# Prologue of the DLRM tower: small-table lookups spread over idle PSUM banks, and the first tile's gathers paced by lookup progress

A Trainium2 kernel in raw Bass, reviewed for correctness before it was run.

## The reference

~~~python
import numpy as np
import jax
import jax.numpy as jnp
def _softmax(x, axis=-1):
    return jax.nn.softmax(x, axis=axis)
def _gelu(x):
    return jax.nn.gelu(x, approximate=True)
def _silu(x):
    return jax.nn.silu(x)
def _sigmoid(x):
    return jax.nn.sigmoid(x)
def _layernorm(x, axis=-1, eps=1e-05):
    m = jnp.mean(x, axis=axis, keepdims=True)
    v = jnp.var(x, axis=axis, keepdims=True)
    return (x - m) / jnp.sqrt(v + eps)
def _scatter_add(tgt, idx, src, axis=0):
    return tgt.at[idx].add(src)
def _segment_sum(src, seg, n):
    return jax.ops.segment_sum(src, seg, n)
kernel_name = 'mk_dlrm_tower_d1_rec_r8_5cd529'
def setup_inputs(seed: int=0):
    np.random.seed(seed)
    _w = jnp.asarray
    def _rec_inputs():
        import jax
        import jax.numpy as jnp
        _tk = jax.random.key(seed)
        ids = jnp.stack([jax.random.randint(jax.random.fold_in(_tk, 200 + f), (2048,), 0, v, jnp.int32) for f, v in enumerate([12500, 1250, 1250, 12500, 125000, 1250, 1250, 12500, 12500, 12500, 1000, 12500, 12500, 1000, 1250, 12500, 1250, 1000, 1250, 1000, 1250, 1000, 1250, 1000, 1000, 1250])], axis=1)
        tbl_0 = 0.05 * jax.random.normal(jax.random.fold_in(_tk, 500 + 0), (12500, 128), jnp.float32)
        tbl_1 = 0.05 * jax.random.normal(jax.random.fold_in(_tk, 500 + 1), (1250, 128), jnp.float32)
        tbl_2 = 0.05 * jax.random.normal(jax.random.fold_in(_tk, 500 + 2), (1250, 128), jnp.float32)
        tbl_3 = 0.05 * jax.random.normal(jax.random.fold_in(_tk, 500 + 3), (12500, 128), jnp.float32)
        tbl_4 = 0.05 * jax.random.normal(jax.random.fold_in(_tk, 500 + 4), (125000, 128), jnp.float32)
        tbl_5 = 0.05 * jax.random.normal(jax.random.fold_in(_tk, 500 + 5), (1250, 128), jnp.float32)
        tbl_6 = 0.05 * jax.random.normal(jax.random.fold_in(_tk, 500 + 6), (1250, 128), jnp.float32)
        tbl_7 = 0.05 * jax.random.normal(jax.random.fold_in(_tk, 500 + 7), (12500, 128), jnp.float32)
        tbl_8 = 0.05 * jax.random.normal(jax.random.fold_in(_tk, 500 + 8), (12500, 128), jnp.float32)
        tbl_9 = 0.05 * jax.random.normal(jax.random.fold_in(_tk, 500 + 9), (12500, 128), jnp.float32)
        tbl_10 = 0.05 * jax.random.normal(jax.random.fold_in(_tk, 500 + 10), (1000, 128), jnp.float32)
        tbl_11 = 0.05 * jax.random.normal(jax.random.fold_in(_tk, 500 + 11), (12500, 128), jnp.float32)
        tbl_12 = 0.05 * jax.random.normal(jax.random.fold_in(_tk, 500 + 12), (12500, 128), jnp.float32)
        tbl_13 = 0.05 * jax.random.normal(jax.random.fold_in(_tk, 500 + 13), (1000, 128), jnp.float32)
        tbl_14 = 0.05 * jax.random.normal(jax.random.fold_in(_tk, 500 + 14), (1250, 128), jnp.float32)
        tbl_15 = 0.05 * jax.random.normal(jax.random.fold_in(_tk, 500 + 15), (12500, 128), jnp.float32)
        tbl_16 = 0.05 * jax.random.normal(jax.random.fold_in(_tk, 500 + 16), (1250, 128), jnp.float32)
        tbl_17 = 0.05 * jax.random.normal(jax.random.fold_in(_tk, 500 + 17), (1000, 128), jnp.float32)
        tbl_18 = 0.05 * jax.random.normal(jax.random.fold_in(_tk, 500 + 18), (1250, 128), jnp.float32)
        tbl_19 = 0.05 * jax.random.normal(jax.random.fold_in(_tk, 500 + 19), (1000, 128), jnp.float32)
        tbl_20 = 0.05 * jax.random.normal(jax.random.fold_in(_tk, 500 + 20), (1250, 128), jnp.float32)
        tbl_21 = 0.05 * jax.random.normal(jax.random.fold_in(_tk, 500 + 21), (1000, 128), jnp.float32)
        tbl_22 = 0.05 * jax.random.normal(jax.random.fold_in(_tk, 500 + 22), (1250, 128), jnp.float32)
        tbl_23 = 0.05 * jax.random.normal(jax.random.fold_in(_tk, 500 + 23), (1000, 128), jnp.float32)
        tbl_24 = 0.05 * jax.random.normal(jax.random.fold_in(_tk, 500 + 24), (1000, 128), jnp.float32)
        tbl_25 = 0.05 * jax.random.normal(jax.random.fold_in(_tk, 500 + 25), (1250, 128), jnp.float32)
        _rk = jax.random.fold_in(_tk, 7)
        r_dense_features = -0.000520686 + 1.00062 * jax.random.normal(jax.random.fold_in(_rk, 101), (2048, 128), jnp.float32)
        W_top1 = 0.0405887 * jax.random.normal(jax.random.fold_in(_tk, 801), (607, 512), jnp.float32)
        W_top2 = 0.0441942 * jax.random.normal(jax.random.fold_in(_tk, 802), (512, 256), jnp.float32)
        W_top3 = 0.0625 * jax.random.normal(jax.random.fold_in(_tk, 803), (256, 1), jnp.float32)
        b_top1 = jnp.zeros((512,), jnp.float32)
        b_top2 = jnp.zeros((256,), jnp.float32)
        return (r_dense_features, ids, tbl_0, tbl_1, tbl_2, tbl_3, tbl_4, tbl_5, tbl_6, tbl_7, tbl_8, tbl_9, tbl_10, tbl_11, tbl_12, tbl_13, tbl_14, tbl_15, tbl_16, tbl_17, tbl_18, tbl_19, tbl_20, tbl_21, tbl_22, tbl_23, tbl_24, tbl_25, W_top1, b_top1, W_top2, b_top2, W_top3)
    r_dense_features, ids, tbl_0, tbl_1, tbl_2, tbl_3, tbl_4, tbl_5, tbl_6, tbl_7, tbl_8, tbl_9, tbl_10, tbl_11, tbl_12, tbl_13, tbl_14, tbl_15, tbl_16, tbl_17, tbl_18, tbl_19, tbl_20, tbl_21, tbl_22, tbl_23, tbl_24, tbl_25, W_top1, b_top1, W_top2, b_top2, W_top3 = _rec_inputs()
    def _L0_rec_setup():
        import jax, jax.numpy as jnp
        import numpy as np
        F = 26
        key = jax.random.key(seed)
        k1, k2 = jax.random.split(key)
        B, D = (2048, 128)
        dense_features = jax.random.normal(k1, (B, D), dtype=jnp.float32)
        sparse_features = jax.random.normal(k2, (B, F, D), dtype=jnp.float32)
        return {'dense_features': dense_features, 'sparse_features': sparse_features}
    _L0_rec_all = _L0_rec_setup()
    _L0_rec_in = {k: v for k, v in _L0_rec_all.items() if k in ()}
    del _L0_rec_all
    return {'r_dense_features': r_dense_features, 'ids': ids, 'tbl_0': tbl_0, 'tbl_1': tbl_1, 'tbl_2': tbl_2, 'tbl_3': tbl_3, 'tbl_4': tbl_4, 'tbl_5': tbl_5, 'tbl_6': tbl_6, 'tbl_7': tbl_7, 'tbl_8': tbl_8, 'tbl_9': tbl_9, 'tbl_10': tbl_10, 'tbl_11': tbl_11, 'tbl_12': tbl_12, 'tbl_13': tbl_13, 'tbl_14': tbl_14, 'tbl_15': tbl_15, 'tbl_16': tbl_16, 'tbl_17': tbl_17, 'tbl_18': tbl_18, 'tbl_19': tbl_19, 'tbl_20': tbl_20, 'tbl_21': tbl_21, 'tbl_22': tbl_22, 'tbl_23': tbl_23, 'tbl_24': tbl_24, 'tbl_25': tbl_25, 'W_top1': W_top1, 'b_top1': b_top1, 'W_top2': W_top2, 'b_top2': b_top2, 'W_top3': W_top3}
def reference(r_dense_features, ids, tbl_0, tbl_1, tbl_2, tbl_3, tbl_4, tbl_5, tbl_6, tbl_7, tbl_8, tbl_9, tbl_10, tbl_11, tbl_12, tbl_13, tbl_14, tbl_15, tbl_16, tbl_17, tbl_18, tbl_19, tbl_20, tbl_21, tbl_22, tbl_23, tbl_24, tbl_25, W_top1, b_top1, W_top2, b_top2, W_top3):
    import jax
    import jax.numpy as jnp
    def _L0_rec_ref(dense_features, sparse_features):
        import jax, jax.numpy as jnp
        import numpy as np
        F = 26
        B, D = dense_features.shape
        combined = jnp.concatenate((dense_features[:, None, :], sparse_features), axis=1)
        interactions = jnp.einsum('bfd,bgd->bfg', combined, combined)
        iu, ju = jnp.triu_indices(F + 1, k=1)
        interactions_flat = interactions[:, iu, ju]
        return jnp.concatenate((dense_features, interactions_flat), axis=1)
    e = jnp.stack([tbl_0[ids[:, 0]], tbl_1[ids[:, 1]], tbl_2[ids[:, 2]], tbl_3[ids[:, 3]], tbl_4[ids[:, 4]], tbl_5[ids[:, 5]], tbl_6[ids[:, 6]], tbl_7[ids[:, 7]], tbl_8[ids[:, 8]], tbl_9[ids[:, 9]], tbl_10[ids[:, 10]], tbl_11[ids[:, 11]], tbl_12[ids[:, 12]], tbl_13[ids[:, 13]], tbl_14[ids[:, 14]], tbl_15[ids[:, 15]], tbl_16[ids[:, 16]], tbl_17[ids[:, 17]], tbl_18[ids[:, 18]], tbl_19[ids[:, 19]], tbl_20[ids[:, 20]], tbl_21[ids[:, 21]], tbl_22[ids[:, 22]], tbl_23[ids[:, 23]], tbl_24[ids[:, 24]], tbl_25[ids[:, 25]]], axis=1)
    z = _L0_rec_ref(r_dense_features, e)
    z = z.reshape(z.shape[0], -1)
    h = jnp.concatenate([z, r_dense_features], axis=1)
    h = jnp.maximum(h @ W_top1 + b_top1, 0.0)
    h = jnp.maximum(h @ W_top2 + b_top2, 0.0)
    y = h @ W_top3
    return y
_drawn_inputs = setup_inputs
def setup_inputs(seed=0):
    import zlib
    import numpy as np
    out = dict(_drawn_inputs(seed))
    spreads = {'b_top1': (0.0, 0.1), 'b_top2': (0.0, 0.1)}
    factors = {}
    for name, (base, spread) in spreads.items():
        noise = np.random.default_rng([zlib.crc32(name.encode()), seed]).standard_normal(out[name].shape)
        drawn = base * np.exp(spread * noise) if base else spread * noise
        out[name] = jnp.asarray(drawn.astype(out[name].dtype))
    for name, factor in factors.items():
        out[name] = (out[name] * factor).astype(out[name].dtype)
    return out
~~~

## The kernel before

This version passed the check below.

~~~python
import numpy as np
import concourse.bass as bass
from concourse import mybir
from contextlib import ExitStack
F32 = mybir.dt.float32
F32R = mybir.dt.float32r
I32 = mybir.dt.int32
ALU = mybir.AluOpType
ACT = mybir.ActivationFunctionType
P = 128
D = 128
BATCH = 2048
TILES = BATCH // P
JT = 2
BLOCKS = TILES // JT
BS = JT * P
N_TABLES = 26
SMALL = (10, 13, 17, 19, 21, 23, 24)
LARGE = tuple(f for f in range(N_TABLES) if f not in SMALL)
ROWS = 1000
CP = 125
CH = ROWS // CP
NS, NG = len(SMALL), len(LARGE)
SLOTS = 1 + NS + NG
ORDER = (0,) + tuple(1 + f for f in SMALL) + tuple(1 + f for f in LARGE)
LOOKUPS = BLOCKS * NS
GS = 4
GROUPS = P // GS
BANK = 512
SEGS = 4
SEG_GROUPS = GROUPS // SEGS
BANK_GROUPS = 4
SEG_BANKS = SEG_GROUPS // BANK_GROUPS
W = P // GS
FT = P * W
FEAT_TILES = 4
TB = 4
CHUNK = tuple((g, min(TB, NG - g)) for g in range(0, NG, TB))
NC = len(CHUNK)
SLOTS_OF_ROWS = 6
TURNS_AT = ((0,), (1,), (2,), tuple(range(3, NC)))
PAIRS = SLOTS * (SLOTS - 1) // 2
DELTAS = PAIRS // SLOTS
XW = SLOTS + DELTAS
PC = 3
PR = PAIRS // PC
H1, H2 = 512, 256
N1, N2 = H1 // P, H2 // P
WANTED = 4
RAW = 4
DENSE = 4
def lookup_at(t, s):
    u = SEGS * (t % 2) + s
    return (t // 2 + 1) * NS + u if u < NS and t // 2 + 1 < BLOCKS else None
def arrivals(q):
    return sum(16 * CHUNK[i % NC][1] for i in range(q % SLOTS_OF_ROWS, q + 1, SLOTS_OF_ROWS))
def tower_program(nc, gather_ids, small_ids, dense_cols, dense_rows, small_tables, large_tables,
                  w_pairs, w_dense, w_dense2, w2, w3, b1, b2, y):
    ctx = ExitStack()
    with ctx:
        def sb(name, shape, dt=F32):
            return ctx.enter_context(nc.sbuf_tensor(name, shape, dt))
        def sem(name):
            return ctx.enter_context(nc.semaphore(name))
        rows = sb("rows", [P, SLOTS_OF_ROWS, TB * D])
        feats = sb("feats", [P, FEAT_TILES * FT])
        onehot = [sb(f"onehot{i}", [CP, CH, BS], F32R) for i in range(2)]
        table_hi = sb("table_hi", [CP, NS, CH * D], F32R)
        table_lo = sb("table_lo", [CP, NS, CH * D], F32R)
        wanted = [sb(f"wanted{i}", [P, BS], I32) for i in range(WANTED)]
        row_no_i = sb("row_no_i", [CP, CH], I32)
        row_no = sb("row_no", [CP, CH])
        one = sb("one", [CP, 1])
        ids = sb("ids", [P, TILES, NG], I32)
        ident = sb("ident", [P, P])
        diag = [sb(f"diag{i}", [P, GROUPS * SLOTS]) for i in range(2)]
        table = sb("table", [P, W * XW])
        pairs = sb("pairs", [P, PAIRS])
        pairs_t = sb("pairs_t", [PR, PC * P])
        dense = [sb(f"dense{i}", [P, P]) for i in range(DENSE)]
        w1_sb = sb("w1_sb", [P, (PC + 1) * H1])
        w_add = sb("w_add", [P, H1])
        w2_sb = sb("w2_sb", [P, N1 * H2])
        w3_sb = sb("w3_sb", [P, N2])
        b1_sb = sb("b1_sb", [P, N1])
        b2_sb = sb("b2_sb", [P, N2])
        h1 = sb("h1", [P, N1 * P])
        h2 = sb("h2", [P, N2 * P])
        y_sb = sb("y_sb", [1, 2 * P])
        turn = [ctx.enter_context(nc.psum_tensor(f"turn{i}", [P, BANK], F32)) for i in range(2)]
        prod = [ctx.enter_context(nc.psum_tensor(f"prod{i}", [P, SEG_BANKS * BANK], F32)) for i in range(2)]
        look = ctx.enter_context(nc.psum_tensor("look", [P, BANK], F32))
        mlp = ctx.enter_context(nc.psum_tensor("mlp", [P, BANK], F32))
        ids_first_in = sem("ids_first_in")
        ids_rest_in = sem("ids_rest_in")
        gathered = [sem(f"gathered{i}") for i in range(SLOTS_OF_ROWS)]
        wanted_in = [sem(f"wanted_in{i}") for i in range(WANTED)]
        raw_in = [sem(f"raw_in{i}") for i in range(RAW)]
        dense_in = [sem(f"dense_in{i}") for i in range(DENSE)]
        w_dense_in = sem("w_dense_in")
        w_in = sem("w_in")
        w1_ready = sem("w1_ready")
        ident_zero = sem("ident_zero")
        ident_ready = sem("ident_ready")
        row_no_made = sem("row_no_made")
        one_made = sem("one_made")
        row_no_ready = sem("row_no_ready")
        pads_ready = sem("pads_ready")
        hi_ready = sem("hi_ready")
        lo_ready = sem("lo_ready")
        onehot_ready = sem("onehot_ready")
        look_full = sem("look_full")
        look_read = sem("look_read")
        turn_full = sem("turn_full")
        turn_read = sem("turn_read")
        dense_placed = sem("dense_placed")
        prod_full = sem("prod_full")
        prod_read = sem("prod_read")
        table_made = sem("table_made")
        table_wrapped = sem("table_wrapped")
        pairs_made = sem("pairs_made")
        pairs_turned = sem("pairs_turned")
        pairs_t_ready = sem("pairs_t_ready")
        l1_full = sem("l1_full")
        h1_ready = sem("h1_ready")
        l2_full = sem("l2_full")
        h2_ready = sem("h2_ready")
        l3_full = sem("l3_full")
        y_ready = sem("y_ready")
        y_stored = [sem(f"y_stored{i}") for i in range(2)]
        tail_l1_full = sem("tail_l1_full")
        tail_h1_ready = [sem(f"tail_h1_ready{i}") for i in range(2)]
        tail_l2_full = sem("tail_l2_full")
        tail_h2_ready = [sem(f"tail_h2_ready{i}") for i in range(2)]
        def slots_of(t):
            return feats[:, t % FEAT_TILES * FT:(t % FEAT_TILES + 1) * FT].rearrange("d (b w) -> d w b", w=W)
        def raw_table(k):
            at = (2 + k % RAW // 2) * FT + k % 2 * CH * D
            return feats[0:CP, at:at + CH * D]
        def tail_bank(n):
            return prod[n // SEG_BANKS][:, (n % SEG_BANKS) * BANK:(n % SEG_BANKS) * BANK + P]
        block = ctx.enter_context(nc.Block())
        @block.sync
        def _(sp):
            def load_wanted(v):
                if v >= WANTED:
                    sp.wait_ge(onehot_ready, v - WANTED + 1)
                sp.dma_start(wanted[v % WANTED][:, :],
                             small_ids[v // NS:v // NS + 1, v % NS, :].broadcast_to([P, BS]))\
                    .then_inc(wanted_in[v % WANTED], 16)
            def load_table(k):
                if k >= RAW:
                    sp.wait_ge(lo_ready, k - RAW + 1)
                else:
                    sp.wait_ge(pads_ready, k // 2 + 1)
                src = small_tables[k].rearrange("(p c) d -> p (c d)", c=CH)
                for a, b in ((0, 112), (112, CP)):
                    sp.dma_start(raw_table(k)[a:b, :], src[a:b, :]).then_inc(raw_in[k % RAW], 16)
            def load_dense(t):
                if t >= DENSE:
                    sp.wait_ge(l1_full, t - DENSE + 1)
                sp.dma_start(dense[t % DENSE][:, :], dense_rows[t]).then_inc(dense_in[t % DENSE], 16)
            def store_result(t):
                sp.wait_ge(y_ready, t + 1)
                sp.dma_start(y[t:t + 1, :], y_sb[:, (t % 2) * P:(t % 2 + 1) * P]).then_inc(y_stored[t % 2], 16)
            for k in range(RAW):
                load_wanted(k)
                load_table(k)
            load_dense(0)
            sp.dma_start(w1_sb[:, PC * H1:], w_dense).then_inc(w_dense_in, 16)
            sp.dma_start(w_add[:, :], w_dense2).then_inc(w_dense_in, 16)
            for k in range(RAW, NS):
                load_wanted(k)
                load_table(k)
            for v in range(NS, NS + WANTED - 1):
                load_wanted(v)
            load_dense(1)
            sp.dma_start(w1_sb[0:PR, 0:PC * H1].rearrange("p (c n) -> p c n", c=PC),
                         w_pairs.rearrange("c p n -> p c n")).then_inc(w_in, 16)
            sp.dma_start(w2_sb[:, :].rearrange("p (c n) -> p c n", c=N1),
                         w2.rearrange("(c p) n -> p c n", c=N1)).then_inc(w_in, 16)
            sp.dma_start(w3_sb[:, :], w3).then_inc(w_in, 16)
            sp.dma_start(b1_sb[:, :], b1).then_inc(w_in, 16)
            sp.dma_start(b2_sb[:, :], b2).then_inc(w_in, 16)
            for t in range(TILES):
                for s in range(SEGS):
                    v = lookup_at(t, s)
                    if v is not None and v + WANTED - 1 < LOOKUPS:
                        load_wanted(v + WANTED - 1)
                    if s == 1 and t + 2 < TILES:
                        load_dense(t + 2)
                    if s == 1 and t >= 2:
                        store_result(t - 2)
            store_result(TILES - 2)
            store_result(TILES - 1)
            for i in range(2):
                sp.wait_ge(y_stored[i], 16 * TILES // 2)
        @block.gpsimd
        def _(gp):
            gp.iota(row_no_i[:, :], pattern=[[1, CH]], base=0, channel_multiplier=CH).then_inc(row_no_made, 1)
            gp.memset(ident[:, :], 0.0).then_inc(ident_zero, 1)
            gp.wait_ge(ident_zero, 1)
            gp.affine_select(out=ident[:, :], in_=ident[:, :], compare_op=ALU.not_equal, fill=1.0,
                             base=0, pattern=[[-1, P]], channel_multiplier=1).then_inc(ident_ready, 1)
            gp.wait_ge(ids_first_in, 16)
            for t in range(TILES):
                if t == 1:
                    gp.wait_ge(ids_rest_in, 16)
                for k, (g, m) in enumerate(CHUNK):
                    q = NC * t + k
                    if q >= SLOTS_OF_ROWS:
                        gp.wait_ge(turn_full, q - SLOTS_OF_ROWS + 1)
                    for f in range(m):
                        gp.indirect_dma_start(rows[:, q % SLOTS_OF_ROWS, f * D:(f + 1) * D], None, large_tables[g + f],
                                              bass.IndirectOffsetOnAxis(ap=ids[:, t, g + f:g + f + 1], axis=0))\
                            .then_inc(gathered[q % SLOTS_OF_ROWS], 16)
        @block.scalar
        def _(act):
            def round_table(k):
                act.wait_ge(raw_in[k % RAW], 32 * (k // RAW + 1))
                nc.scalar.activation(table_hi[:, k, :], raw_table(k), ACT.Copy).then_inc(hi_ready, 1)
            def empty_lookup(v):
                act.wait_ge(look_full, v + 1)
                at = v // NS % 2 * JT * FT
                nc.scalar.activation(feats[:, at:at + JT * FT].rearrange("d (b w) -> d w b", w=W)[:, 1 + v % NS, :],
                                     look[:, 0:BS], ACT.Copy)\
                    .then_inc(look_read, 1)
            def empty_turn(t, k):
                q, (g, m) = NC * t + k, CHUNK[k]
                act.wait_ge(turn_full, q + 1)
                nc.scalar.activation(slots_of(t)[:, 1 + NS + g:1 + NS + g + m, :],
                                     turn[q % 2][:, 0:m * P].rearrange("d (f b) -> d f b", f=m), ACT.Copy)\
                    .then_inc(turn_read, 1)
            def place_dense(t):
                act.wait_ge(dense_in[t % DENSE], 16 * (t // DENSE + 1))
                nc.scalar.activation(slots_of(t)[:, 0, :].rearrange("d (n s) -> d n s", s=GS),
                                     dense[t % DENSE][:, :].rearrange("d (s n) -> d n s", s=GS), ACT.Copy)\
                    .then_inc(dense_placed, 1)
            def read_products(t, s):
                act.wait_ge(prod_full, SEGS * t + s + 1)
                if s == 0 and t >= 2:
                    act.wait_ge(table_made, t - 1)
                for i in range(GS):
                    last = nc.scalar.activation(
                        diag[t % 2][W * i:W * (i + 1), s * SEG_GROUPS * SLOTS:(s + 1) * SEG_GROUPS * SLOTS],
                        prod_part(prod[s % 2], i), ACT.Copy)
                last.then_inc(prod_read, 1)
            def copy_pairs(t, bank=mlp):
                act.wait_ge(pairs_turned, t + 1)
                nc.scalar.activation(pairs_t[:, :], bank[0:PR, 0:PC * P], ACT.Copy).then_inc(pairs_t_ready, 1)
            def copy_result(t):
                act.wait_ge(l3_full, t + 1)
                if t >= 2:
                    act.wait_ge(y_stored[t % 2], 16 * (t // 2))
                nc.scalar.activation(y_sb[:, (t % 2) * P:(t % 2 + 1) * P], mlp[0:1, 0:P], ACT.Copy).then_inc(y_ready, 1)
            act.dma_start(ids[:, 0, :], gather_ids[0]).then_inc(ids_first_in, 16)
            act.dma_start(ids[:, 1:, :], gather_ids[1:].rearrange("t p n -> p t n")).then_inc(ids_rest_in, 16)
            act.wait_ge(one_made, 1)
            nc.scalar.activation(y_sb[0:1, 0:1], one[0:1, :], ACT.Relu)
            round_table(0)
            place_dense(0)
            for k in range(NS):
                if k + 1 < NS:
                    round_table(k + 1)
                empty_lookup(k)
                if 1 <= k <= NC:
                    empty_turn(0, k - 1)
            for t in range(TILES):
                for s in range(SEGS):
                    read_products(t, s)
                    if s == 0 and t >= 2:
                        copy_result(t - 2)
                    if t + 1 < TILES:
                        for k in TURNS_AT[s]:
                            empty_turn(t + 1, k)
                        if s == 1:
                            place_dense(t + 1)
                    if (v := lookup_at(t, s)) is not None:
                        empty_lookup(v)
                    if s == 1 and t >= 1:
                        copy_pairs(t - 1)
            copy_result(TILES - 2)
            copy_pairs(TILES - 1, look)
            for n in range(0, N1, 2):
                act.wait_ge(tail_l1_full, n + 1)
                nc.scalar.activation(h1[:, n * P:(n + 1) * P], tail_bank(n), ACT.Relu, bias=b1_sb[:, n:n + 1])\
                    .then_inc(tail_h1_ready[0], 1)
            act.wait_ge(tail_l2_full, 1)
            nc.scalar.activation(h2[:, 0:P], turn[0][:, 0:P], ACT.Relu, bias=b2_sb[:, 0:1])\
                .then_inc(tail_h2_ready[0], 1)
            copy_result(TILES - 1)
        @block.vector
        def _(dve):
            def one_hot(v):
                dve.wait_ge(wanted_in[v % WANTED], 16 * (v // WANTED + 1))
                if v >= 2:
                    dve.wait_ge(look_full, v - 1)
                for c in range(CH):
                    made = nc.vector.tensor_scalar(onehot[v % 2][:, c, :], wanted[v % WANTED][0:CP, :],
                                                   row_no[:, c:c + 1], None, ALU.is_equal)
                made.then_inc(onehot_ready, 1)
            def make_table(t):
                dve.wait_ge(prod_read, SEGS * (t + 1))
                if t:
                    dve.wait_ge(pairs_made, t)
                by_row = table[:, :].rearrange("p (i x) -> p i x", x=XW)
                nc.vector.transpose(by_row[:, :, 0:SLOTS].rearrange("p i j -> p j i"),
                                    diag[t % 2][:, :].rearrange("p (n j) -> p j n", j=SLOTS)).then_inc(table_made, 1)
                dve.wait_ge(table_made, t + 1)
                wrapped = slice(SLOTS - DELTAS, SLOTS)
                nc.vector.tensor_copy(by_row[:, wrapped, SLOTS:XW], by_row[:, wrapped, 0:DELTAS])\
                    .then_inc(table_wrapped, 1)
                dve.wait_ge(table_wrapped, t + 1)
                if t:
                    dve.wait_ge(pairs_turned, t)
                after = bass.AP(tensor=table[:, :].tensor, offset=1, ap=[[W * XW, P], [XW + 1, SLOTS], [1, DELTAS]])
                nc.vector.tensor_copy(pairs[:, :].rearrange("p (i k) -> p i k", k=DELTAS), after)\
                    .then_inc(pairs_made, 1)
            def finish(out, bank, bias, n):
                return nc.vector.tensor_scalar(out[:, n * P:(n + 1) * P], bank, bias[:, n:n + 1], 0.0, ALU.add, ALU.max)
            def finish_first_layer(t):
                dve.wait_ge(l1_full, t + 1)
                for n in range(N1):
                    last = finish(h1, mlp[:, n * P:(n + 1) * P], b1_sb, n)
                last.then_inc(h1_ready, 1)
            def finish_second_layer(t):
                dve.wait_ge(l2_full, t + 1)
                for n in range(N2):
                    last = finish(h2, mlp[:, n * P:(n + 1) * P], b2_sb, n)
                last.then_inc(h2_ready, 1)
            for i in range(2, FEAT_TILES):
                nc.vector.memset(slots_of(i)[:, SLOTS:W, :], 0.0).then_inc(pads_ready, 1)
            nc.vector.memset(one[:, :], 1.0).then_inc(one_made, 1)
            for i in range(2):
                nc.vector.memset(slots_of(i)[:, SLOTS:W, :], 0.0).then_inc(pads_ready, 1)
            dve.wait_ge(row_no_made, 1)
            nc.vector.tensor_copy(row_no[:, :], row_no_i[:, :]).then_inc(row_no_ready, 1)
            dve.wait_ge(row_no_ready, 1)
            for k in range(NS):
                one_hot(k)
                dve.wait_ge(hi_ready, k + 1)
                nc.vector.tensor_tensor(table_lo[:, k, :], raw_table(k), table_hi[:, k, :].bitcast(F32),
                                        ALU.subtract).then_inc(lo_ready, 1)
            one_hot(NS)
            dve.wait_ge(w_dense_in, 32)
            nc.vector.tensor_tensor(w1_sb[:, PC * H1:], w1_sb[:, PC * H1:], w_add[:, :], ALU.add).then_inc(w1_ready, 1)
            for t in range(TILES):
                for s in range(SEGS):
                    v = lookup_at(t, s)
                    if v is not None and v + 1 < LOOKUPS:
                        one_hot(v + 1)
                    if s == 0 and t >= 1:
                        make_table(t - 1)
                        if t == 1:
                            dve.wait_ge(w_in, 5 * 16)
                    if s == 2 and t >= 1:
                        finish_first_layer(t - 1)
                    if s == 3 and t >= 1:
                        finish_second_layer(t - 1)
            make_table(TILES - 1)
            for n in range(1, N1, 2):
                dve.wait_ge(tail_l1_full, n + 1)
                finish(h1, tail_bank(n), b1_sb, n).then_inc(tail_h1_ready[1], 1)
            dve.wait_ge(tail_l2_full, 2)
            finish(h2, turn[1][:, 0:P], b2_sb, 1).then_inc(tail_h2_ready[1], 1)
        @block.tensor
        def _(pe):
            def look_up(v):
                k = v % NS
                if v < NS:
                    pe.wait_ge(hi_ready, k + 1)
                    pe.wait_ge(lo_ready, k + 1)
                pe.wait_ge(onehot_ready, v + 1)
                if v:
                    pe.wait_ge(look_read, v)
                for c in range(CH):
                    for part in (table_hi, table_lo):
                        last = nc.tensor.matmul(look[:, 0:BS], part[:, k, c * D:(c + 1) * D], onehot[v % 2][:, c, :],
                                                start=(c == 0 and part is table_hi),
                                                stop=(c == CH - 1 and part is table_lo))
                last.then_inc(look_full, 1)
            def turn_rows(t, k):
                q, (g, m) = NC * t + k, CHUNK[k]
                pe.wait_ge(gathered[q % SLOTS_OF_ROWS], arrivals(q))
                if q >= 2:
                    pe.wait_ge(turn_read, q - 1)
                for f in range(m):
                    last = nc.tensor.transpose(turn[q % 2][:, f * P:(f + 1) * P],
                                               rows[:, q % SLOTS_OF_ROWS, f * D:(f + 1) * D], ident[:, :])
                last.then_inc(turn_full, 1)
            def products(t, s):
                m = SEGS * t + s
                if s == 0:
                    pe.wait_ge(turn_read, NC * (t + 1))
                    pe.wait_ge(look_read, NS * (t // 2 + 1))
                    pe.wait_ge(dense_placed, t + 1)
                if m >= 2:
                    pe.wait_ge(prod_read, m - 1)
                for g in range(SEG_GROUPS):
                    at = t % FEAT_TILES * FT + (s * SEG_GROUPS + g) * P
                    own = feats[:, at:at + P]
                    to = (g // BANK_GROUPS) * BANK + (g % BANK_GROUPS) * GS * SLOTS
                    last = nc.tensor.matmul(prod[s % 2][:, to:to + GS * SLOTS], own,
                                            own.rearrange("d (s w) -> d s w", w=W)[:, :, 0:SLOTS],
                                            start=True, stop=True)
                last.then_inc(prod_full, 1)
            def turn_pairs(t, bank=mlp):
                pe.wait_ge(pairs_made, t + 1)
                if t and bank is mlp:
                    pe.wait_ge(y_ready, t)
                for c in range(PC):
                    last = nc.tensor.transpose(bank[0:PR, c * P:(c + 1) * P], pairs[:, c * PR:(c + 1) * PR], ident[:, :])
                last.then_inc(pairs_turned, 1)
            def first_layer(t):
                pe.wait_ge(pairs_t_ready, t + 1)
                pe.wait_ge(dense_in[t % DENSE], 16 * (t // DENSE + 1))
                for n in range(N1):
                    for c in range(PC):
                        nc.tensor.matmul(mlp[:, n * P:(n + 1) * P], w1_sb[0:PR, c * H1 + n * P:c * H1 + (n + 1) * P],
                                         pairs_t[:, c * P:(c + 1) * P], start=(c == 0), stop=False)
                    last = nc.tensor.matmul(mlp[:, n * P:(n + 1) * P],
                                            w1_sb[:, PC * H1 + n * P:PC * H1 + (n + 1) * P],
                                            dense[t % DENSE][:, :], start=False, stop=True)
                last.then_inc(l1_full, 1)
            def second_layer(t):
                pe.wait_ge(h1_ready, t + 1)
                for n in range(N2):
                    for c in range(N1):
                        last = nc.tensor.matmul(mlp[:, n * P:(n + 1) * P],
                                                w2_sb[:, c * H2 + n * P:c * H2 + (n + 1) * P],
                                                h1[:, c * P:(c + 1) * P], start=(c == 0), stop=(c == N1 - 1))
                last.then_inc(l2_full, 1)
            def third_layer(t):
                pe.wait_ge(h2_ready, t + 1)
                for c in range(N2):
                    last = nc.tensor.matmul(mlp[0:1, 0:P], w3_sb[:, c:c + 1], h2[:, c * P:(c + 1) * P],
                                            start=(c == 0), stop=(c == N2 - 1))
                last.then_inc(l3_full, 1)
            pe.wait_ge(ident_ready, 1)
            pe.wait_ge(pads_ready, FEAT_TILES)
            for k in range(NS):
                look_up(k)
                if 1 <= k <= NC:
                    turn_rows(0, k - 1)
            for t in range(TILES):
                for s in range(SEGS):
                    products(t, s)
                    if s == 0 and t >= 2:
                        third_layer(t - 2)
                    if t + 1 < TILES:
                        for k in TURNS_AT[s]:
                            turn_rows(t + 1, k)
                    if (v := lookup_at(t, s)) is not None:
                        look_up(v)
                    if t == 1 and s == 1:
                        pe.wait_ge(w1_ready, 1)
                        pe.wait_ge(w_in, 5 * 16)
                    if s == 1 and t >= 1:
                        turn_pairs(t - 1)
                    if s == 2 and t >= 1:
                        first_layer(t - 1)
                    if s == 3 and t >= 1:
                        second_layer(t - 1)
            third_layer(TILES - 2)
            last_dense = dense[(TILES - 1) % DENSE]
            pe.wait_ge(dense_in[(TILES - 1) % DENSE], 16 * TILES // DENSE)
            pe.wait_ge(prod_read, SEGS * TILES)
            for n in range(N1):
                nc.tensor.matmul(tail_bank(n), w1_sb[:, PC * H1 + n * P:PC * H1 + (n + 1) * P], last_dense[:, :],
                                 start=True, stop=False)
            turn_pairs(TILES - 1, look)
            pe.wait_ge(pairs_t_ready, TILES)
            for n in range(N1):
                for c in range(PC):
                    last = nc.tensor.matmul(tail_bank(n), w1_sb[0:PR, c * H1 + n * P:c * H1 + (n + 1) * P],
                                            pairs_t[:, c * P:(c + 1) * P], start=False, stop=(c == PC - 1))
                last.then_inc(tail_l1_full, 1)
            for n in range(N2):
                for c in range(N1):
                    pe.wait_ge(tail_h1_ready[c % 2], c // 2 + 1)
                    last = nc.tensor.matmul(turn[n][:, 0:P], w2_sb[:, c * H2 + n * P:c * H2 + (n + 1) * P],
                                            h1[:, c * P:(c + 1) * P], start=(c == 0), stop=(c == N1 - 1))
                last.then_inc(tail_l2_full, 1)
            pe.wait_ge(y_ready, TILES - 1)
            for c in range(N2):
                pe.wait_ge(tail_h2_ready[c], 1)
                last = nc.tensor.matmul(mlp[0:1, 0:P], w3_sb[:, c:c + 1], h2[:, c * P:(c + 1) * P],
                                        start=(c == 0), stop=(c == N2 - 1))
            last.then_inc(l3_full, 1)
def prod_part(buf, i):
    return buf[W * i:W * (i + 1), :].rearrange("p (k r) -> p k r", k=SEG_BANKS)[:, :, 0:BANK_GROUPS * GS * SLOTS]\
        .rearrange("p k (g r) -> p k g r", g=BANK_GROUPS)[:, :, :, i * SLOTS:(i + 1) * SLOTS]
def kernel(**inputs):
    import concourse.bacc as bacc
    from concourse import mybir as _mybir
    from concourse.bass_utils import run_bass_kernel_spmd
    arr = {k: np.ascontiguousarray(v) for k, v in inputs.items()}
    ids, x, w1 = arr["ids"], arr["r_dense_features"], arr["W_top1"]
    by_column = ids.reshape(TILES, GS, GROUPS, N_TABLES).transpose(0, 2, 1, 3).reshape(TILES, P, N_TABLES)
    x_column = x.reshape(TILES, GS, GROUPS, D).transpose(0, 2, 1, 3).reshape(BLOCKS, BS, D)
    first = np.arange(SLOTS).repeat(DELTAS)
    second = (first + np.tile(np.arange(1, DELTAS + 1), SLOTS)) % SLOTS
    a, c = np.array(ORDER)[first], np.array(ORDER)[second]
    lo, hi = np.minimum(a, c), np.maximum(a, c)
    pair_row = D + lo * SLOTS - lo * (lo + 1) // 2 + hi - lo - 1
    feeds = {
        "gather_ids": by_column[:, :, list(LARGE)],
        "small_ids": by_column.reshape(BLOCKS, BS, N_TABLES)[:, :, list(SMALL)].transpose(0, 2, 1),
        "dense_cols": x_column.transpose(0, 2, 1),
        "dense_rows": x.reshape(TILES, P, D).transpose(0, 2, 1),
        **{f"tbl_{f}": arr[f"tbl_{f}"] for f in range(N_TABLES)},
        "w_pairs": w1[pair_row].reshape(PC, PR, H1),
        "w_dense": w1[:D],
        "w_dense2": w1[D + PAIRS:],
        "w2": arr["W_top2"],
        "w3": arr["W_top3"].reshape(N2, P).T,
        "b1": arr["b_top1"].reshape(N1, P).T,
        "b2": arr["b_top2"].reshape(N2, P).T,
    }
    feeds = {f"in_{k}": np.ascontiguousarray(v) for k, v in feeds.items()}
    nc = bacc.Bacc("TRN2", target_bir_lowering=False, num_devices=1)
    ap = {k: nc.dram_tensor(k, v.shape, _mybir.dt.from_np(v.dtype), kind="ExternalInput").ap()
          for k, v in feeds.items()}
    y = nc.dram_tensor("out_y", (TILES, P), F32, kind="ExternalOutput").ap()
    tower_program(nc, ap["in_gather_ids"], ap["in_small_ids"], ap["in_dense_cols"], ap["in_dense_rows"],
                  [ap[f"in_tbl_{f}"] for f in SMALL], [ap[f"in_tbl_{f}"] for f in LARGE],
                  ap["in_w_pairs"], ap["in_w_dense"], ap["in_w_dense2"], ap["in_w2"], ap["in_w3"],
                  ap["in_b1"], ap["in_b2"], y)
    r = run_bass_kernel_spmd(nc, [feeds], core_ids=[0])
    return r.results[0]["out_y"].reshape(BATCH, 1)
~~~

## The change

In the prologue the seven one-hot lookups shared the single `look` bank, so each waited for ScalarE to empty the one before it. The change gives lookups 1 to 5 the `mlp` bank and the four `prod` banks, which are idle until the first products, so TensorE can run ahead of ScalarE. It also holds back the later gather chunks of tile 0 with `LOOKUPS_BEFORE`, so that their DMA traffic does not compete with the table loads that feed the lookups.

~~~diff
--- before.py
+++ after.py
@@ -45,8 +45,9 @@
 PC = 3
 PR = PAIRS // PC
 H1, H2 = 512, 256
 N1, N2 = H1 // P, H2 // P
+LOOKUPS_BEFORE = {2: 4, 3: 6, 4: 7}
 WANTED = 4
 RAW = 4
 DENSE = 4
 def lookup_at(t, s):
@@ -138,8 +139,14 @@
             at = (2 + k % RAW // 2) * FT + k % 2 * CH * D
             return feats[0:CP, at:at + CH * D]
         def tail_bank(n):
             return prod[n // SEG_BANKS][:, (n % SEG_BANKS) * BANK:(n % SEG_BANKS) * BANK + P]
+        def look_bank(v):
+            if v in (0, NS - 1) or v >= NS:
+                return look
+            if v == 1:
+                return mlp
+            return prod[(v - 2) // SEG_BANKS][:, (v - 2) % SEG_BANKS * BANK:((v - 2) % SEG_BANKS + 1) * BANK]
         block = ctx.enter_context(nc.Block())
         @block.sync
         def _(sp):
             def load_wanted(v):
@@ -207,8 +214,10 @@
                 if t == 1:
                     gp.wait_ge(ids_rest_in, 16)
                 for k, (g, m) in enumerate(CHUNK):
                     q = NC * t + k
+                    if t == 0 and k in LOOKUPS_BEFORE:
+                        gp.wait_ge(look_full, LOOKUPS_BEFORE[k])
                     if q >= SLOTS_OF_ROWS:
                         gp.wait_ge(turn_full, q - SLOTS_OF_ROWS + 1)
                     for f in range(m):
                         gp.indirect_dma_start(rows[:, q % SLOTS_OF_ROWS, f * D:(f + 1) * D], None, large_tables[g + f],
@@ -222,9 +231,9 @@
             def empty_lookup(v):
                 act.wait_ge(look_full, v + 1)
                 at = v // NS % 2 * JT * FT
                 nc.scalar.activation(feats[:, at:at + JT * FT].rearrange("d (b w) -> d w b", w=W)[:, 1 + v % NS, :],
-                                     look[:, 0:BS], ACT.Copy)\
+                                     look_bank(v)[:, 0:BS], ACT.Copy)\
                     .then_inc(look_read, 1)
             def empty_turn(t, k):
                 q, (g, m) = NC * t + k, CHUNK[k]
                 act.wait_ge(turn_full, q + 1)
@@ -370,13 +379,15 @@
                 if v < NS:
                     pe.wait_ge(hi_ready, k + 1)
                     pe.wait_ge(lo_ready, k + 1)
                 pe.wait_ge(onehot_ready, v + 1)
-                if v:
+                if v == NS - 1:
+                    pe.wait_ge(look_read, 1)
+                elif v >= NS:
                     pe.wait_ge(look_read, v)
                 for c in range(CH):
                     for part in (table_hi, table_lo):
-                        last = nc.tensor.matmul(look[:, 0:BS], part[:, k, c * D:(c + 1) * D], onehot[v % 2][:, c, :],
+                        last = nc.tensor.matmul(look_bank(v)[:, 0:BS], part[:, k, c * D:(c + 1) * D], onehot[v % 2][:, c, :],
                                                 start=(c == 0 and part is table_hi),
                                                 stop=(c == CH - 1 and part is table_lo))
                 last.then_inc(look_full, 1)
             def turn_rows(t, k):
~~~

## The check

The check is the build for the chip, then a run in the instruction-level simulator with its race detector on. The run must end, and the outputs must be finite and agree with the reference within bounds. The ways it can end:

A. it passes
B. a data race: two accesses to the same memory (SBUF, PSUM or DRAM) that nothing orders, a PSUM bank conflict among them
C. a semaphore race: a wait that different increments can meet, or an increment or clear that is not ordered with a wait and can change what the wait sees
D. deadlock or hang: instructions wait on each other for ever, whether the build finds the cycle, the simulator stops, or the run times out
E. NaN or inf turns up in an output or on the way
F. wrong values: finite, but they differ from the reference by more than the check allows
G. a read of memory that was never written or still holds another tile's data, or an access out of bounds
H. the build refuses the kernel: no space, an operand or instruction that the hardware rules do not allow, or a check of the builder such as low-precision accumulation
I. the chip stops the program with an error

## The review, before the run

**PSUM reuse.** `look_bank` maps v=0 to `look`, v=1 to `mlp`, v=2..5 to the four `prod` banks, and v=6 and later to `look`.
- Lookups 1 to 5 are each the first use of their bank, so they need no read wait.
- Lookup 6 overwrites lookup 0, covered by `pe.wait_ge(look_read, 1)`. ScalarE alone increments `look_read`, in order, so 1 means lookup 0 was copied out.
- For v>=7, `pe.wait_ge(look_read, v)` is the old rule.
- `products(0, 0)` first waits `look_read >= NS * 1 = 7`, so all four `prod` banks are drained before products write them.
- `mlp` is next written by `turn_pairs(0)`, later in TensorE order than that wait.
- Each ScalarE copy waits `look_full >= v + 1` and uses the same `look_bank(v)`.
- The Trainium skill's PSUM page asks for ordering by bank and quadrant. Every reused bank has it.

**Shapes.** Each target is `[:, 0:256]` fp32, 1 KiB inside one 2 KiB bank. The `start` and `stop` flags are unchanged, with one accumulation group per bank.

**One-hot buffers.** `one_hot(v)` waits `look_full >= v - 1`, which is lookup v-2, the last user of `onehot[v % 2]`. This still holds with TensorE running ahead.

**Feature columns.** In the prologue (lookups 0 to 6) `empty_lookup` writes tiles 0 and 1, while raw tables sit in tiles 2 and 3. There is no overlap between these.

**The new gpsimd waits.** This place deserves the least trust: `gp.wait_ge(look_full, LOOKUPS_BEFORE[k])` with `{2: 4, 3: 6, 4: 7}`. These waits must fit the unchanged TensorE prologue:

`for k in range(NS): look_up(k); if 1 <= k <= NC: turn_rows(0, k - 1)`

Chunk c is therefore transposed right after `look_up(c + 1)`, when `look_full` can be at most c+2. `turn_rows` first waits `gathered[q % SLOTS_OF_ROWS] >= arrivals(q)`, which needs gpsimd to have issued that chunk.
- Chunks 0 and 1 have no new wait. They are safe.
- Chunk 2 needs `look_full >= 4`. Lookups 0 to 3 come before `turn_rows(0, 2)`, so this is met exactly.
- Chunk 3 needs `look_full >= 6`, so `look_up(5)` must finish. TensorE reaches `turn_rows(0, 3)` straight after `look_up(4)`, with `look_full` at 5.
- Chunk 4 needs 7, but `turn_rows(0, 4)` comes after `look_up(5)`, at 6. It has the same fault.

At chunk 3, TensorE waits for `gathered[3] >= arrivals(3) = 64`. Only the four DMAs of q=3 can supply that before q=9.

Gpsimd stands in front of those DMAs waiting for a sixth `look_full` increment, and only TensorE makes it, after the transposes it is blocked on. Neither wait can ever be met. The TensorE page of the Trainium skill says that matmuls keep program order and only weight loads are pulled ahead, so `look_up(5)` cannot slip past the transposes.

The other engines pile up behind this:
- ScalarE stops in `empty_turn(0, 3)` on `turn_full >= 4`.
- VectorE stops in `one_hot(7)` on `look_full >= 6`.
- SP stops on `onehot_ready >= 8` for `load_wanted(11)`.

No timing avoids it, because the cycle is in the program orders. The largest values this order allows are 4, 5 and 6 for chunks 2, 3 and 4.

**Anything earlier.** Before the stall only lookups 0 to 4 and chunks 0 to 2 run. All are ordered by the waits above, and `rows` slots 0 to 2 are first uses. Each of `look_full` and `look_read` has one in-order producer, so no threshold is ambiguous. The numerics are untouched.

Chances: A 2%, B 1%, C 1%, D 94%, E 0%, F 0%, G 1%, H 1%, I 0%.

Forecast: D.

## The result

The version deadlocked.

~~~text
DeadlockException: Deadlock detected!
simulate(): machine quiescent with 18 timeline(s) still parked — deadlock:
  core 0 I-101: parked on SemWait { wait: SyncWait { sync_type: semaphore, id: 131, ant_name: Some("onehot_ready"), wait_mode: sem_ge_imm, wait_value: Some(8), wait_reg: None }, receive_overhead_ns: 0 }
  core 0 I-1286: parked on SemWait { wait: SyncWait { sync_type: semaphore, id: 134, ant_name: Some("turn_full"), wait_mode: sem_ge_imm, wait_value: Some(4), wait_reg: None }, receive_overhead_ns: 8 }
  core 0 I-1288: parked on DeviceAcquire { device: Engine { engine: Activation, component: WAIT_STAGE }, role: OTHER, parts: DeviceParts { mask: 65535, mode: 0 } }
  core 0 I-1290: parked on DeviceAcquire { device: Engine { engine: Activation, component: WAIT_STAGE }, role: OTHER, parts: DeviceParts { mask: 65535, mode: 0 } }
  core 0 I-1292: parked on DeviceAcquire { device: Engine { engine: Activation, component: WAIT_STAGE }, role: OTHER, parts: DeviceParts { mask: 65535, mode: 0 } }
  core 0 I-1294: parked on DeviceAcquire { device: Engine { engine: Activation, component: WAIT_STAGE }, role: OTHER, parts: DeviceParts { mask: 65535, mode: 0 } }
  core 0 I-1296: parked on DeviceAcquire { device: Engine { engine: Activation, component: WAIT_STAGE }, role: OTHER, parts: DeviceParts { mask: 65535, mode: 0 } }
  core 0 I-1297: parked on DeviceAcquire { device: Engine { engine: Activation, component: WAIT_STAGE }, role: OTHER, parts: DeviceParts { mask: 65535, mode: 0 } }
  core 0 I-1298: parked on DeviceAcquire { device: Engine { engine: Activation, component: WAIT_STAGE }, role: OTHER, parts: DeviceParts { mask: 65535, mode: 0 } }
  core 0 I-1299: parked on DeviceAcquire { device: Engine { engine: Activation, component: WAIT_STAGE }, role: OTHER, parts: DeviceParts { mask: 65535, mode: 0 } }
  core 0 I-1306: parked on DeviceAcquire { device: Engine { engine: Activation, component: ISSUE_QUEUE }, role: OTHER, parts: DeviceParts { mask: 65535, mode: 0 } }
  core 0 I-2082: parked on SemWait { wait: SyncWait { sync_type: semaphore, id: 129, ant_name: Some("hi_ready"), wait_mode: sem_ge_imm, wait_value: Some(7), wait_reg: None }, receive_overhead_ns: 7 }
  core 0 I-2084: parked on DeviceAcquire { device: Engine { engine: DVE, component: WAIT_STAGE }, role: OTHER, parts: DeviceParts { mask: 65535, mode: 0 } }
  core 0 I-2944: parked on SemWait { wait: SyncWait { sync_type: semaphore, id: 105, ant_name: Some("gathered3"), wait_mode: sem_ge_imm, wait_value: Some(64)
~~~

## The repair

A later version passed the same check. Against the failing version:

~~~diff
--- before.py
+++ after.py
@@ -47,6 +47,7 @@
 H1, H2 = 512, 256
 N1, N2 = H1 // P, H2 // P
 LOOKUPS_BEFORE = {2: 4, 3: 6, 4: 7}
+FIRST_TURNS = {3: (0,), 4: (1,), 6: (2, 3, 4)}
 WANTED = 4
 RAW = 4
 DENSE = 4
@@ -272,8 +273,8 @@
                 if k + 1 < NS:
                     round_table(k + 1)
                 empty_lookup(k)
-                if 1 <= k <= NC:
-                    empty_turn(0, k - 1)
+                for c in FIRST_TURNS.get(k, ()):
+                    empty_turn(0, c)
             for t in range(TILES):
                 for s in range(SEGS):
                     read_products(t, s)
@@ -451,8 +452,8 @@
             pe.wait_ge(pads_ready, FEAT_TILES)
             for k in range(NS):
                 look_up(k)
-                if 1 <= k <= NC:
-                    turn_rows(0, k - 1)
+                for c in FIRST_TURNS.get(k, ()):
+                    turn_rows(0, c)
             for t in range(TILES):
                 for s in range(SEGS):
                     products(t, s)
~~~

## Which parts matter

Each of these was run through the same check:

- only the part of the repair at lines 50 to 50 (from `WANTED = 4`) of the failing version: deadlocked, as before
- the repair without its part at lines 275 to 276 (from `if 1 <= k <= NC:`) of the failing version: deadlocked, as before
- the repair without its part at lines 454 to 455 (from `if 1 <= k <= NC:`) of the failing version: deadlocked, as before

## Why

The fault is a cycle between two program orders. GpSimd's new wait asks for a lookup count that TensorE can reach only after it has used the gather which that wait holds back.

On GpSimd, in tile 0, the code order is: `gp.wait_ge(look_full, LOOKUPS_BEFORE[k])`, then the indirect DMAs of chunk k. With `LOOKUPS_BEFORE = {2: 4, 3: 6, 4: 7}`, chunk 3 is issued only after six increments of `look_full`.

On TensorE the prologue runs `look_up(k)` and then, for `1 <= k <= NC`, `turn_rows(0, k - 1)`. Chunk 3 is therefore transposed on trip k=4, after `look_up(4)` and before `look_up(5)`. At that point `look_full` is 5.

`turn_rows(0, 3)` begins with `pe.wait_ge(gathered[q % SLOTS_OF_ROWS], arrivals(q))`. Here q = 3, and chunk 3 holds four tables, so the wait is for 64 on `gathered3`. The tool shows exactly that: `gathered3` with `wait_value: Some(64)`. Before q = 9, which GpSimd issues later, only chunk 3's DMAs can supply it, GpSimd is in front of them waiting for the sixth lookup, and the sixth lookup is behind TensorE's wait.

The other printed waits follow from this one:
- ScalarE on trip k=4 does `round_table(5)`, `empty_lookup(4)` and then `empty_turn(0, 3)`, which needs `turn_full` at 4. That is the `turn_full` line.
- `round_table(6)` comes on ScalarE's trip k=5, so `hi_ready` stays at 6. VectorE finishes `one_hot(6)` and stops at `dve.wait_ge(hi_ready, k + 1)` with k=6, the printed `hi_ready` wait for 7.
- `onehot_ready` is then 7, so SP stops at 8, in `load_wanted(11)`.

GpSimd's own line does not appear in the printed text, which breaks off at the `gathered3` entry. Its place is read from the code.

Chunk 4 has the same fault one step later: it needs 7, but trip k=5 gives at most 6. Chunk 2 needs 4 and gets 4 on trip k=3.

The repair leaves the thresholds alone and moves the consumers. With `FIRST_TURNS = {3: (0,), 4: (1,), 6: (2, 3, 4)}`, TensorE transposes chunks 2, 3 and 4 after `look_up(6)`, when all seven lookups are issued. GpSimd's waits for 4, 6 and 7 are then all met by work ahead of those transposes. This cures the cycle.

Both loops must move together, and the runs of parts confirm it:
- Without the TensorE part, the original cycle stays, because `turn_rows(0, 3)` still stands between `look_up(4)` and `look_up(5)`. That run deadlocked.
- Without the ScalarE part, a second cycle appears by the code. ScalarE on trip k=1 waits in `empty_turn(0, 0)` for `turn_full` 1, with `hi_ready` at 3, since `round_table(3)` is on trip k=2. TensorE would make that increment only after `look_up(3)`, which needs `hi_ready` at 4. That run deadlocked; its message is not printed.
- The `FIRST_TURNS` line alone changes nothing, since nothing reads it. It deadlocked too.

The new banks in `look_bank` and the relaxed `look_read` waits have nothing to do with the deadlock; they stand unchanged in the version that passed. Lowering the thresholds to `{2: 4, 3: 5, 4: 6}` would also break the cycle by this arithmetic, but it was not run, and neither was removing the GpSimd wait.

## On a chip

The same waits would never be met on a chip, because the cycle lies in the instruction order of GpSimd and TensorE and not in timing. The Trainium skill's page on debugging hangs names an unsatisfiable set of semaphore waits as a cause of a kernel hang, ended by the execute timeout; no chip run of this version is shown.

## The review in hindsight

The review forecast D, and its cause is the one the tool reports. The deciding step was to set each value in `LOOKUPS_BEFORE` against the largest `look_full` TensorE can have made before it consumes that chunk: "`look_full` can be at most c+2". That gave 5 against 6 for chunk 3 and located the stall at `gathered[3] >= arrivals(3) = 64`, as printed. The ScalarE and SP waits, `turn_full >= 4` and `onehot_ready >= 8`, also matched.

One detail was wrong: "VectorE stops in `one_hot(7)` on `look_full >= 6`." The tool shows VectorE on `hi_ready` at 7. The review assumed that VectorE leaves its `for k in range(NS)` loop. On trip k=6 that loop has `dve.wait_ge(hi_ready, k + 1)`, and `round_table(6)` stands on ScalarE behind the stalled `empty_turn(0, 3)`, so `one_hot(7)` is never reached. Carrying the ScalarE stall into VectorE's waits would have shown it. The forecast did not depend on this.

## What to carry to other kernels

When a new wait paces a producer by a consumer's progress, compute for each trip the largest count the consumer can reach before it needs that producer's output, and check that the threshold does not exceed it. One step too many closes a cycle that no timing can open: here 6 was asked where 5 was possible. When work is then moved on one engine, move the matching step on every engine that follows the same order, since moving either loop alone still deadlocked here.
